# Rescheduling the next super-block's projection, split and stacking one block earlier, prefetching query tiles two blocks ahead, and issuing the row-maximum DMAs from the scalar engine's queue

A Trainium2 kernel in raw Bass, reviewed for correctness before it was run.

## The reference

~~~python
import numpy as np
import jax
import jax.numpy as jnp
def _softmax(x, axis=-1):
    return jax.nn.softmax(x, axis=axis)
def _gelu(x):
    return jax.nn.gelu(x, approximate=True)
def _silu(x):
    return jax.nn.silu(x)
def _sigmoid(x):
    return jax.nn.sigmoid(x)
def _layernorm(x, axis=-1, eps=1e-05):
    m = jnp.mean(x, axis=axis, keepdims=True)
    v = jnp.var(x, axis=axis, keepdims=True)
    return (x - m) / jnp.sqrt(v + eps)
def _scatter_add(tgt, idx, src, axis=0):
    return tgt.at[idx].add(src)
def _segment_sum(src, seg, n):
    return jax.ops.segment_sum(src, seg, n)
kernel_name = 'mk_seq_postln_d1_jaxref_r4_6c9aba'
def setup_inputs(seed: int=0):
    np.random.seed(seed)
    _w = jnp.asarray
    def _L0_attn_setup():
        import jax, jax.numpy as jnp
        import numpy as np
        D_MODEL = 256
        N_HEADS = 16
        N_GROUPS = 4
        CONTEXT_LEN = 128
        D_H = D_MODEL // N_HEADS
        GROUP_SIZE = N_HEADS // N_GROUPS
        B, S = (4, 512)
        key = jax.random.key(seed)
        ks = jax.random.split(key, 9)
        s = 0.02
        return {'x': jax.random.normal(ks[0], (B, S, D_MODEL), dtype=jnp.float32), 'Wq': jax.random.normal(ks[1], (D_MODEL, D_MODEL), dtype=jnp.float32) * s, 'bq': jax.random.normal(ks[2], (D_MODEL,), dtype=jnp.float32) * s, 'Wk': jax.random.normal(ks[3], (D_MODEL, N_GROUPS * D_H), dtype=jnp.float32) * s, 'bk': jax.random.normal(ks[4], (N_GROUPS * D_H,), dtype=jnp.float32) * s, 'Wv': jax.random.normal(ks[5], (D_MODEL, N_GROUPS * D_H), dtype=jnp.float32) * s, 'bv': jax.random.normal(ks[6], (N_GROUPS * D_H,), dtype=jnp.float32) * s, 'Wo': jax.random.normal(ks[7], (D_MODEL, D_MODEL), dtype=jnp.float32) * s, 'bo': jax.random.normal(ks[8], (D_MODEL,), dtype=jnp.float32) * s}
    _L0_attn_in = _L0_attn_setup()
    def _L0_ffn_setup():
        import jax, jax.numpy as jnp
        import numpy as np
        DIM = 256
        def _reference_tuple_inner(x, W_r, W_k, W_v, mu_r, mu_k):
            B, T, C = x.shape
            x_prev = jnp.concatenate([jnp.zeros((B, 1, C), x.dtype), x[:, :-1, :]], axis=1)
            xr = mu_r * x + (1.0 - mu_r) * x_prev
            xk = mu_k * x + (1.0 - mu_k) * x_prev
            r = jax.nn.sigmoid(jnp.einsum('btc,dc->btd', xr, W_r))
            k = jnp.einsum('btc,dc->btd', xk, W_k)
            k_act = jnp.square(jax.nn.relu(k))
            out = r * jnp.einsum('btc,dc->btd', k_act, W_v)
            new_state = x[:, -1, :]
            return (out, new_state)
        key = jax.random.key(seed)
        ks = jax.random.split(key, 6)
        B, T, C = (8, 512, DIM)
        x = jax.random.normal(ks[0], (B, T, C), dtype=jnp.float32)
        s = 1.0 / np.sqrt(C)
        W_r = jax.random.uniform(ks[1], (C, C), jnp.float32, -s, s)
        W_k = jax.random.uniform(ks[2], (C, C), jnp.float32, -s, s)
        W_v = jax.random.uniform(ks[3], (C, C), jnp.float32, -s, s)
        mu_r = jax.random.uniform(ks[4], (C,), jnp.float32)
        mu_k = jax.random.uniform(ks[5], (C,), jnp.float32)
        return {'x': x, 'W_r': W_r, 'W_k': W_k, 'W_v': W_v, 'mu_r': mu_r, 'mu_k': mu_k}
    _L0_ffn_in = _L0_ffn_setup()
    _d = {'L0_attn_x': _L0_attn_in['x'], 'L0_attn_Wq': _L0_attn_in['Wq'], 'L0_attn_bq': _L0_attn_in['bq'], 'L0_attn_Wk': _L0_attn_in['Wk'], 'L0_attn_bk': _L0_attn_in['bk'], 'L0_attn_Wv': _L0_attn_in['Wv'], 'L0_attn_bv': _L0_attn_in['bv'], 'L0_attn_Wo': _L0_attn_in['Wo'], 'L0_attn_bo': _L0_attn_in['bo'], 'L0_ffn_W_r': _L0_ffn_in['W_r'], 'L0_ffn_W_k': _L0_ffn_in['W_k'], 'L0_ffn_W_v': _L0_ffn_in['W_v'], 'L0_ffn_mu_r': _L0_ffn_in['mu_r'], 'L0_ffn_mu_k': _L0_ffn_in['mu_k']}
    _x0 = _d['L0_attn_x']
    _d['L0_attn_x'] = jax.random.normal(jax.random.fold_in(jax.random.key(seed), 1), (1, 4096, 256), dtype=_x0.dtype)
    del _x0
    return _d
def reference(L0_attn_x, L0_attn_Wq, L0_attn_bq, L0_attn_Wk, L0_attn_bk, L0_attn_Wv, L0_attn_bv, L0_attn_Wo, L0_attn_bo, L0_ffn_W_r, L0_ffn_W_k, L0_ffn_W_v, L0_ffn_mu_r, L0_ffn_mu_k):
    def _L0_attn_ref(x, Wq, bq, Wk, bk, Wv, bv, Wo, bo):
        import jax, jax.numpy as jnp
        import numpy as np
        D_MODEL = 256
        N_HEADS = 16
        N_GROUPS = 4
        CONTEXT_LEN = 128
        D_H = D_MODEL // N_HEADS
        GROUP_SIZE = N_HEADS // N_GROUPS
        B, S = (4, 512)
        b, s = (x.shape[0], x.shape[1])
        q = (x @ Wq + bq).reshape(b, s, N_GROUPS, GROUP_SIZE, D_H)
        q = jnp.transpose(q, (0, 2, 3, 1, 4))
        k = jnp.transpose((x @ Wk + bk).reshape(b, s, N_GROUPS, D_H), (0, 2, 1, 3))
        v = jnp.transpose((x @ Wv + bv).reshape(b, s, N_GROUPS, D_H), (0, 2, 1, 3))
        scores = jnp.einsum('bghqd,bgkd->bghqk', q, k) / jnp.sqrt(jnp.float32(D_H))
        i = jnp.arange(s)
        j = jnp.arange(s)
        upper = (i - CONTEXT_LEN)[:, None] >= j[None, :]
        lower = i[:, None] < j[None, :]
        mask = upper | lower
        scores = jnp.where(mask, jnp.float32(-1000000000.0), scores)
        att = jax.nn.softmax(scores, axis=-1)
        out = jnp.einsum('bghqk,bgkd->bghqd', att, v)
        out = jnp.transpose(out, (0, 3, 1, 2, 4)).reshape(b, s, D_MODEL)
        return out @ Wo + bo
    def _L0_ffn_ref(x, W_r, W_k, W_v, mu_r, mu_k):
        import jax, jax.numpy as jnp
        import numpy as np
        DIM = 256
        def _reference_tuple_inner(x, W_r, W_k, W_v, mu_r, mu_k):
            B, T, C = x.shape
            x_prev = jnp.concatenate([jnp.zeros((B, 1, C), x.dtype), x[:, :-1, :]], axis=1)
            xr = mu_r * x + (1.0 - mu_r) * x_prev
            xk = mu_k * x + (1.0 - mu_k) * x_prev
            r = jax.nn.sigmoid(jnp.einsum('btc,dc->btd', xr, W_r))
            k = jnp.einsum('btc,dc->btd', xk, W_k)
            k_act = jnp.square(jax.nn.relu(k))
            out = r * jnp.einsum('btc,dc->btd', k_act, W_v)
            new_state = x[:, -1, :]
            return (out, new_state)
        return _reference_tuple_inner(x, W_r, W_k, W_v, mu_r, mu_k)[0]
    x = L0_attn_x
    x = _layernorm(x + _L0_attn_ref(x, L0_attn_Wq, L0_attn_bq, L0_attn_Wk, L0_attn_bk, L0_attn_Wv, L0_attn_bv, L0_attn_Wo, L0_attn_bo), axis=-1)
    x = _layernorm(x + _L0_ffn_ref(x, L0_ffn_W_r, L0_ffn_W_k, L0_ffn_W_v, L0_ffn_mu_r, L0_ffn_mu_k), axis=-1)
    return x
_drawn_inputs = setup_inputs
def setup_inputs(seed=0):
    import zlib
    import numpy as np
    out = dict(_drawn_inputs(seed))
    spreads = {}
    factors = {'L0_attn_Wq': 8.0,
     'L0_attn_bq': 8.0,
     'L0_attn_Wk': 8.0,
     'L0_attn_bk': 8.0,
     'L0_attn_Wv': 5.693,
     'L0_attn_bv': 8.0,
     'L0_attn_Wo': 4.586,
     'L0_attn_bo': 2.925,
     'L0_ffn_W_r': 3.18,
     'L0_ffn_mu_r': 6.398}
    for name, (base, spread) in spreads.items():
        noise = np.random.default_rng([zlib.crc32(name.encode()), seed]).standard_normal(out[name].shape)
        drawn = base * np.exp(spread * noise) if base else spread * noise
        out[name] = jnp.asarray(drawn.astype(out[name].dtype))
    for name, factor in factors.items():
        out[name] = (out[name] * factor).astype(out[name].dtype)
    return out
~~~

## The kernel before

This version passed the check below.

Parts that the change does not touch are left out, as marked.

~~~python
from contextlib import ExitStack
import concourse.bass as bass
from concourse import mybir
F32 = mybir.dt.float32
BF16 = mybir.dt.bfloat16
ALU = mybir.AluOpType
ACT = mybir.ActivationFunctionType
AX_X = mybir.AxisListType.X
P = 128
HEADS = 16
GROUPS = 4
HPG = HEADS // GROUPS
WINDOW = 128
BLK = 128
SUB = 32
NSUB = BLK // SUB
TILE_KEYS = WINDOW + SUB
SB_BLKS = 4
SB = SB_BLKS * BLK
NTILE = GROUPS * NSUB
TPB = 3
NMAXB = -(-NTILE // TPB)
NSCORE = 2 * GROUPS
PARTS = 3
Q_PART = (0, 0, 0, 1, 1, 2)
K_PART = (0, 1, 2, 0, 1, 0)
NREP = len(Q_PART)
VCOL = 32
MASKED = -1e30
EPS = 1e-5
def attention_channel_mix(nc, x, Wq, bq, Wk, bk, Wv, bv, Wo, bo, W_r, W_k, W_v, mu_r, mu_k, out):
    S, D = x.shape[1], x.shape[2]
    DH = D // HEADS
    DKV = GROUPS * DH
    DC = D // P
    NBLK = S // BLK
    NSB = S // SB
    QCH = D // P
    NCH = QCH + 1
    ROWS = NREP * DH
    SCALE = float(DH) ** -0.5
# ... lines 42 to 45 left out
    q_dram = nc.dram_tensor("q_parts", [2, PARTS, SB_BLKS, QCH, P, BLK], BF16, kind="Internal").ap()
    k_dram = nc.dram_tensor("k_parts", [PARTS, DKV, S], BF16, kind="Internal").ap()
    SPILLS = 16 * (PARTS * QCH + 1)
    STACKS = 16 * 2 * NREP
    MAX_IN = 16 * HPG
    N_CONST = 8
    N_SMALL = 16 * (QCH * P // DH + 7)
    with ExitStack() as ctx:
        def sb(name, shape, dt=F32):
            return ctx.enter_context(nc.sbuf_tensor(name, shape, dt))
        def bank(name, dt=F32):
            return ctx.enter_context(nc.psum_tensor(name, [P, 512], dt))
        def sem(name):
            return ctx.enter_context(nc.semaphore(name))
# ... lines 60 to 183 left out
        def later(t, n):
            return not isinstance(t, int) or t >= n
        def at(j, par, d):
            return (j + d) % SB_BLKS, par ^ ((j + d) // SB_BLKS & 1)
        def stored(s, j):
# ... lines 189 to 194 left out
        def run(eng, start, step, tail=None):
# ... lines 196 to 204 left out
            for j in range(SB_BLKS, SB_BLKS + 3):
                step(NSB - 1, j, 1, project=False, maxima=False, scores=False)
            if tail:
                tail()
        def behind(t, j, scores, n):
            return later(t, n) and (scores or j - n < SB_BLKS)
        @block.sync
        def _(sp):
            def load_x(s):
                sp.dma_start(x_in[:, :, :], x_sb[s]).then_inc(s_x, 16)
            def spill_q(s, par, m):
                sp.wait_ge(s_lo, s * NCH + m + 1)
                sp.nop(nofuse=True)
                for a in range(PARTS):
                    sp.dma_start(q_dram[par, a, :, m].rearrange("j p t -> p j t"),
                                 parts[:, m, a, :].rearrange("p (j t) -> p j t", t=BLK)).then_inc(s_spill, 16)
            def spill_k(s):
                sp.wait_ge(s_lo, s * NCH + NCH)
                sp.nop(nofuse=True)
                sp.dma_start(k_dram[:, :, bass.ds(s * SB, SB)].rearrange("a p t -> p a t"),
                             parts[0:DKV, QCH]).then_inc(s_spill, 16)
            def stack_q(s, par, rep):
                if rep == 0:
                    sp.wait_ge(s_spill, s * SPILLS + 16 * PARTS * QCH)
                    sp.nop(nofuse=True)
                    if later(s, 2):
                        sp.wait_ge(s_score, scored(s * SB_BLKS - SB_BLKS - 1, NSCORE - 1))
                        sp.nop(nofuse=True)
                sp.dma_start(qs[rep * DH:(rep + 1) * DH, par].rearrange("d j (m x) g t -> d (j m) (x g t)", m=QCH),
                             q_dram[par, Q_PART[rep]].rearrange("j m (d y) t -> d (j m) (y t)", d=DH)
                             ).then_inc(s_stack, 16)
            def stack_k(s, par, rep):
                if rep == 0:
                    sp.wait_ge(s_spill, s * SPILLS + SPILLS)
                    sp.nop(nofuse=True)
                src = k_dram[K_PART[rep]].rearrange("(g d) t -> d g t", d=DH)
                if not later(s, 1):
                    sp.dma_start(ks[rep * DH:(rep + 1) * DH, par, :, WINDOW:], src[:, :, 0:SB]).then_inc(s_stack, 16)
                else:
                    sp.dma_start(ks[rep * DH:(rep + 1) * DH, par],
                                 src[:, :, bass.ds(s * SB - WINDOW, WINDOW + SB)]).then_inc(s_stack, 16)
            def max_in(t, j, par):
                sp.wait_ge(s_maxrow, t + 1)
                sp.nop(nofuse=True)
                for h in range(HPG):
                    sp.dma_start(qs[ROWS:ROWS + PARTS, par, j, h].rearrange("a g t -> a (g t)"),
                                 max_rows[0:PARTS * NTILE, j % 2, h * SUB:(h + 1) * SUB]).then_inc(s_maxin, 16)
            def store(t, buf):
                sp.wait_ge(s_out, t + 1)
                sp.nop(nofuse=True)
                sp.dma_start(out_blk[t], out_t[:, buf]).then_inc(s_store[buf], 16)
            def start():
                load_x(0)
                sp.dma_start(wq_raw[:, :, :], Wq.rearrange("(c p) n -> p c n", p=P)).then_inc(s_wqkv, 16)
                sp.dma_start(wqkv[:, :, D:D + DKV], Wk.rearrange("(c p) n -> p c n", p=P)).then_inc(s_wqkv, 16)
                sp.dma_start(wqkv[:, :, D + DKV:], Wv.rearrange("(c p) n -> p c n", p=P)).then_inc(s_wqkv, 16)
                sp.dma_start(wo[:, :, :], Wo.rearrange("(c p) n -> p c n", p=P)).then_inc(s_wo, 16)
                for n, w in enumerate((W_r, W_k, W_v)):
                    sp.dma_start(w_raw[:, n], w.rearrange("(c p) n -> p c n", p=P)).then_inc(s_wffn, 16)
                sp.wait_ge(s_const, N_CONST)
                sp.nop(nofuse=True)
                for h in range(1, HPG):
                    sp.dma_start(edge_f[h * SUB:(h + 1) * SUB], edge_f[0:SUB]).then_inc(s_edge, 16)
                    sp.dma_start(first_f[h * SUB:(h + 1) * SUB], first_f[0:SUB]).then_inc(s_edge, 16)
                for m in range(QCH):
                    spill_q(0, 0, m)
                for rep in range(NREP):
                    stack_q(0, 0, rep)
                spill_k(0)
                for rep in range(NREP):
                    stack_k(0, 0, rep)
                max_in(0, 0, 0)
            def step(s, j, par, project, maxima, scores):
                t = s * SB_BLKS + j
                if project and j == 0:
                    sp.wait_ge(s_xtr, s * DC + DC)
                    sp.nop(nofuse=True)
                    sp.wait_ge(s_xbo, s + 1)
                    sp.nop(nofuse=True)
                    load_x(s + 1)
                if project and j == 1:
                    for m in range(QCH):
                        spill_q(s + 1, 1 - par, m)
                    for rep in range(NREP // 2):
                        stack_q(s + 1, 1 - par, rep)
                if project and j == 2:
                    for rep in range(NREP // 2, NREP):
                        stack_q(s + 1, 1 - par, rep)
                    spill_k(s + 1)
                    for rep in range(NREP):
                        stack_k(s + 1, 1 - par, rep)
                if behind(t, j, scores, 3):
                    store(t - 3, (j - 3) % 2)
                if maxima:
                    jn, pn = at(j, par, 1)
                    max_in(t + 1, jn, pn)
            def tail():
                for buf in range(2):
                    sp.wait_ge(s_store[buf], 16 * (NBLK // 2) + 1)
                    sp.nop(nofuse=True)
            run(sp, start, step, tail)
        @block.gpsimd
        def _(pool):
            def x_plus_bo(s, par):
                pool.wait_ge(s_x, s * 16 + 16)
                nc.gpsimd.tensor_tensor(x_bo[:, par], x_in[:, :, :],
                                        bo_b[:, :].unsqueeze(1).to_broadcast([P, SB_BLKS, D]), ALU.add).then_inc(s_xbo, 1)
            def rest_of(s, m):
                pool.wait_ge(s_hi, s * NCH + m + 1)
                nc.gpsimd.tensor_tensor(rest[:, m], proj[:, m], parts[:, m, 0], ALU.subtract).then_inc(s_rest, 1)
            def mask(t, i, buf):
                pool.wait_ge(s_exp, scored(t, i))
                pool.nop(nofuse=True)
                v = probs[:, buf, i].rearrange("p (h q) -> p h q", q=BLK)
                sign = 1 if i % 2 else -1
                nc.gpsimd.affine_select(out=v, in_=v, compare_op=ALU.is_ge if i % 2 else ALU.is_gt, fill=0.0,
                                        base=0, pattern=[[0, HPG], [sign, BLK]],
                                        channel_multiplier=-sign).then_inc(s_prob, 1)
            def rstd(u, var, out_, ready, steps, done):
                pool.wait_ge(ready, u * steps + steps)
                nc.gpsimd.tensor_tensor(out_[:, :], var[:, :], minus_half[:, :], ALU.pow).then_inc(done, 1)
            def start():
                nc.gpsimd.memset(ident[:, :], 0.0).then_inc(s_const, 1)
                nc.gpsimd.memset(edge_f[0:SUB], 0.0).then_inc(s_const, 1)
                nc.gpsimd.memset(first_f[0:SUB], 0.0).then_inc(s_const, 1)
                nc.gpsimd.memset(minus_half[:, :], -0.5).then_inc(s_const, 1)
                pool.wait_ge(s_const, 4)
                nc.gpsimd.affine_select(out=ident[:, :], in_=ident[:, :], compare_op=ALU.not_equal, fill=1.0, base=0,
                                        pattern=[[-1, P]], channel_multiplier=1).then_inc(s_ident, 1)
                nc.gpsimd.affine_select(out=edge_f[0:SUB, 0], in_=edge_f[0:SUB, 0], compare_op=ALU.is_gt, fill=MASKED,
                                        base=0, pattern=[[1, SUB]], channel_multiplier=-1).then_inc(s_const, 1)
                nc.gpsimd.affine_select(out=edge_f[0:SUB, 1], in_=edge_f[0:SUB, 1], compare_op=ALU.is_ge, fill=MASKED,
                                        base=0, pattern=[[-1, SUB]], channel_multiplier=1).then_inc(s_const, 1)
                nc.gpsimd.affine_select(out=first_f[0:SUB], in_=first_f[0:SUB], compare_op=ALU.is_ge, fill=MASKED,
                                        base=-WINDOW, pattern=[[SUB, NSUB], [1, TILE_KEYS]],
                                        channel_multiplier=0).then_inc(s_const, 1)
                pool.wait_ge(s_const, 7)
                nc.gpsimd.affine_select(out=first_f[0:SUB, :, WINDOW:], in_=first_f[0:SUB, :, WINDOW:],
                                        compare_op=ALU.is_ge, fill=MASKED, base=0, pattern=[[0, NSUB], [-1, SUB]],
                                        channel_multiplier=1).then_inc(s_const, 1)
                pool.wait_ge(s_small, N_SMALL)
                x_plus_bo(0, 0)
                for m in range(NCH):
                    rest_of(0, m)
            def step(s, j, par, project, maxima, scores):
                t = s * SB_BLKS + j
                if behind(t, j, scores, 3):
                    rstd(t - 3, var2, rstd2, s_ln2, 3, s_rstd2)
                for i in range(NSCORE):
                    if scores and (i % 2 or later(t, 1)):
                        mask(t, i, j % 2)
                    if i == 2 and behind(t, j, scores, 2):
                        u, un = (j - 2) % 2, t - 2
                        pool.wait_ge(s_x2t, un + 1)
                        if later(un, 1):
                            pool.wait_ge(s_x2p, un)
                        nc.gpsimd.tensor_tensor(diff[:, :, :], x2_t[:, u, :, 1:], x2_t[:, u, :, 0:BLK],
                                                ALU.subtract).then_inc(s_diff, 1)
                    if i == 5 and behind(t, j, scores, 2):
                        pool.wait_ge(s_relu, t - 1)
                        nc.gpsimd.tensor_tensor(act_k[:, :, :], relu_k[:, :, :], relu_k[:, :, :],
                                                ALU.mult).then_inc(s_act_k, 1)
                    if project and j == 1 and i in (2, 4, 6):
                        rest_of(s + 1, i // 2 - 1)
                    if project and j == 2 and i == 0:
                        if later(s, 1):
                            pool.wait_ge(s_y1, s * SB_BLKS)
                        x_plus_bo(s + 1, 1 - par)
                if behind(t, j, scores, 1):
                    rstd(t - 1, var1, rstd1, s_ln1, 3, s_rstd1)
            run(pool, start, step)
        @block.scalar
        def _(act):
            def x_t_copy(s, c):
                act.wait_ge(s_xtr, s * DC + c + 1)
                if later(s, 1):
                    act.wait_ge(s_proj, s * NCH)
                nc.scalar.copy(x_t[:, c], proj_ps[:, 0:SB]).then_inc(s_xt, 1)
            def proj_copy(s, m):
                act.wait_ge(s_proj, s * NCH + m + 1)
                if later(s, 1):
                    act.wait_ge(s_lo, s * NCH - NCH + m + 1)
                    if m == QCH:
                        act.wait_ge(s_vtr, s)
                nc.scalar.activation(proj[:, m], proj_ps[:, 0:SB], ACT.Identity,
                                     bias=bias_qkv[:, m:m + 1]).then_inc(s_pcp, 1)
            def max_row_copy(t, j):
                act.wait_ge(s_maxtr, t + 1)
                if later(t, 2):
                    act.wait_ge(s_maxin, t * MAX_IN - MAX_IN)
                nc.scalar.copy(max_rows[0:PARTS * NTILE, j % 2],
                               max_ps[0][0:PARTS * NTILE, 0:P // 2].bitcast(BF16)).then_inc(s_maxrow, 1)
            def exps(t, i, buf):
                act.wait_ge(s_score, scored(t, i))
                if i <= 1 and later(t, 2):
                    act.wait_ge(s_av, t - 1)
                nc.scalar.activation(probs[:, buf, i], score_ps[i % 2][:, :], ACT.Exp, scale=SCALE).then_inc(s_exp, 1)
            def start():
                bq_v = bq.rearrange("(g m h d o) -> m h g d o", g=GROUPS, m=QCH, d=DH, o=1)
                step_d = P // DH
                for m in range(QCH):
                    for hg in range(step_d):
                        act.dma_start(bias_qkv[hg:hg + step_d * (DH - 1) + 1:step_d, m:m + 1],
                                      bq_v[m, hg // GROUPS, hg % GROUPS]).then_inc(s_small, 16)
                act.dma_start(bias_qkv[0:DKV, QCH:], bk.rearrange("(p c) -> p c", c=1)).then_inc(s_small, 16)
                act.dma_start(bias_qkv[DKV:P, QCH:], bv.rearrange("(p c) -> p c", c=1)).then_inc(s_small, 16)
                for w, vec in enumerate((mu_r, mu_k)):
                    for c in range(DC):
                        act.dma_start(mu[:, w, c:c + 1], vec[c * P:(c + 1) * P].rearrange("(p o) -> p o", o=1)).then_inc(s_small, 16)
                act.dma_start(bo_b[:, :], bo.rearrange("(o n) -> o n", o=1).to_broadcast([P, D])).then_inc(s_small, 16)
                x_t_copy(0, 0)
                x_t_copy(0, 1)
                act.wait_ge(s_small, N_SMALL)
                for m in range(NCH):
                    proj_copy(0, m)
                for n in range(3):
                    for c in range(DC):
                        act.wait_ge(s_wtr, DC * n + c + 1)
                        nc.scalar.copy(w_t[:, n, c], (gen0, gen1)[c][:, 0:D]).then_inc(s_wcp, 1)
                max_row_copy(0, 0)
            def step(s, j, par, project, maxima, scores):
                t = s * SB_BLKS + j
                for i in range(NSCORE):
                    if scores and (i % 2 or later(t, 1)):
                        exps(t, i, j % 2)
                    if project and j == 0 and i in (3, 4):
                        x_t_copy(s + 1, i - 3)
                    if project and j == 0 and i == 6:
                        proj_copy(s + 1, 0)
                    if project and j == 1 and i in (0, 2):
                        proj_copy(s + 1, i // 2 + 1)
                    if i == 1 and behind(t, j, scores, 2):
                        act.wait_ge(s_x2tr, t - 1)
                        if later(t, 4):
                            act.wait_ge(s_mix, (t - 3) * 4)
                        nc.scalar.copy(x2_t[:, (j - 2) % 2, :, 1:],
                                       gen0[:, 0:DC * BLK].rearrange("p (c q) -> p c q", q=BLK)).then_inc(s_x2t, 1)
                    if i == 3 and maxima:
                        max_row_copy(t + 1, j + 1)
                    if i == 3 and behind(t, j, scores, 1):
                        act.wait_ge(s_av, t)
                        nc.scalar.copy(att_t[:, :], av_ps[:, :]).then_inc(s_att_t, 1)
                    if i == 4 and behind(t, j, scores, 2):
                        act.wait_ge(s_r, t - 1)
                        nc.scalar.activation(tanh_r[:, :], gen1[:, 0:D], ACT.Tanh, scale=0.5).then_inc(s_tanh, 1)
                        act.wait_ge(s_k, t - 1)
                        nc.scalar.activation(relu_k[:, :, :], gen0[:, 0:DC * BLK].rearrange("p (c q) -> p c q", q=BLK),
                                             ACT.Relu).then_inc(s_relu, 1)
                    if i == 5 and behind(t, j, scores, 1):
                        act.wait_ge(s_ctr, t)
                        nc.scalar.copy(att_c[:, :, :],
                                       gen0[:, 0:D].rearrange("p (c q) -> p c q", q=BLK)).then_inc(s_att_c, 1)
            run(act, start, step)
        @block.vector
        def _(dve):
            def hi(s, m):
                dve.wait_ge(s_pcp, s * NCH + m + 1)
                if later(s, 1):
                    dve.wait_ge(s_spill, s * SPILLS)
                nc.vector.tensor_copy(parts[:, m, 0], proj[:, m]).then_inc(s_hi, 1)
            def mid_lo(s, m):
                dve.wait_ge(s_rest, s * NCH + m + 1)
                nc.vector.tensor_copy(parts[:, m, 1], rest[:, m]).then_inc(s_mid, 1)
                dve.wait_ge(s_mid, s * NCH + m + 1)
                nc.vector.tensor_tensor(parts[:, m, 2], rest[:, m], parts[:, m, 1], ALU.subtract).then_inc(s_lo, 1)
            def val_copy(s, par):
                dve.wait_ge(s_vtr, s + 1)
                if later(s, 2):
                    dve.wait_ge(s_av, s * SB_BLKS - 3)
                nc.vector.tensor_copy(vals[:, par, :, :, 0:DH],
                                      proj_ps[:, 0:SB].rearrange("p (j x g d) -> p j x g d", x=2, g=GROUPS, d=DH)[:, :, 1]
                                      ).then_inc(s_val, 1)
            def tile_q(t, s, j, par):
                if j == 0:
                    dve.wait_ge(s_stack, s * STACKS + STACKS)
                nc.vector.tensor_copy(q_tiles[:, j % 2].rearrange("r n (h q) -> r n h q", q=SUB),
                                      qs[0:ROWS, par, j].rearrange("r h g (n q) -> r (g n) h q", q=SUB)
                                      ).then_inc(s_tiles, 1)
            def tile_max(t, i):
                n = min(TPB, NTILE - TPB * i)
                dve.wait_ge(s_maxsc, t * NMAXB + i + 1)
                nc.vector.tensor_reduce(neg_max[:, TPB * i:TPB * i + n],
                                        max_ps[i % 2][:, 0:n * TILE_KEYS].rearrange("p (n k) -> p n k", k=TILE_KEYS),
                                        AX_X, ALU.max, negate=True).then_inc(s_max, 1)
            def cut_max(t, j):
                mp = max_parts[:, j % 2]
# ... lines 491 to 498 left out
            def moments(u, y, y_done, stats, mv, var, done):
                dve.wait_ge(y_done, u + 1)
                nc.vector.bn_stats(stats[:, :], y[:, :]).then_inc(done, 1)
                dve.wait_ge(done, u * 3 + 1)
                dve.nop(nofuse=True)
                nc.vector.bn_aggr(mv[:, :], stats[:, :]).then_inc(done, 1)
                dve.wait_ge(done, u * 3 + 2)
                nc.vector.tensor_scalar(var[:, :], mv[:, 1:2], EPS, None, ALU.add).then_inc(done, 1)
            def start():
                dve.wait_ge(s_wqkv, 48)
                for c in range(DC):
                    for m in range(QCH):
# ... lines 511 to 513 left out
                        ).then_inc(s_wqp, 1)
                nc.vector.memset(ks[ROWS:P], 1.0).then_inc(s_zero, 1)
                nc.vector.memset(ks[0:ROWS, 0, :, 0:WINDOW], 0.0).then_inc(s_zero, 1)
                nc.vector.memset(vals[:, :, :, :, DH:DH + 1], 1.0).then_inc(s_zero, 1)
                nc.vector.memset(vals[:, :, :, :, DH + 1:], 0.0).then_inc(s_zero, 1)
# ... lines 519 to 522 left out
                nc.vector.tensor_copy(ident_b[:, :], ident[:, :]).then_inc(s_masks, 1)
                for m in range(NCH):
                    hi(0, m)
                    if m:
                        mid_lo(0, m - 1)
                mid_lo(0, NCH - 1)
                val_copy(0, 0)
                dve.wait_ge(s_edge, 16 * 2 * (HPG - 1))
                for n in range(TPB):
                    nc.vector.tensor_copy(edge_mask[:, n], edge_f[:, :, :]).then_inc(s_masks, 1)
                nc.vector.tensor_copy(first_mask[:, :, :], first_f[:, :, :]).then_inc(s_masks, 1)
                tile_q(0, 0, 0, 0)
                for i in range(NMAXB):
                    tile_max(0, i)
                cut_max(0, 0)
            def step(s, j, par, project, maxima, scores):
                t = s * SB_BLKS + j
                f1, f2, f3 = (behind(t, j, scores, n) for n in (1, 2, 3))
                jv, pv = at(j, par, -1)
                u2 = (j - 2) % 2
                for i in range(NSCORE):
                    if maxima and i == 0:
                        jn, pn = at(j, par, 1)
                        tile_q(t + 1, s if j < SB_BLKS - 1 else s + 1, jn, pn)
                    if maxima and i < NMAXB // 2:
                        tile_max(t + 1, 2 * i)
                        tile_max(t + 1, 2 * i + 1)
                    if i == 0 and f2:
                        dve.wait_ge(s_rstd1, t - 1)
                        if later(t, 4):
                            dve.wait_ge(s_x2tr, t - 3)
                            dve.wait_ge(s_y2, t - 3)
                        nc.vector.tensor_scalar(x2[:, u2], y1[:, :], mv1[:, 0:1], rstd1[:, 0:1],
                                                ALU.subtract, ALU.mult).then_inc(s_x2, 1)
                        if later(t, 3):
                            dve.wait_ge(s_x2t, t - 2)
                            nc.vector.tensor_copy(x2_t[:, u2, :, 0:1],
                                                  x2_t[:, 1 - u2, :, BLK:BLK + 1]).then_inc(s_x2p, 1)
                    if i == 1 and f3:
                        dve.wait_ge(s_rstd2, t - 2)
                        if later(t, 5):
                            dve.wait_ge(s_store[(j - 3) % 2], stored(s, j))
                        nc.vector.tensor_scalar(out_t[:, (j - 3) % 2], y2[:, :], mv2[:, 0:1], rstd2[:, 0:1],
                                                ALU.subtract, ALU.mult).then_inc(s_out, 1)
                    if project and j == 1 and i in (1, 3, 5, 7):
                        if i > 1:
                            mid_lo(s + 1, i // 2 - 1)
                        if i < 7:
                            hi(s + 1, i // 2)
                    if project and j == 1 and i == 6:
                        val_copy(s + 1, 1 - par)
                    if i == 2 and f2:
                        dve.wait_ge(s_diff, t - 1)
                        for w in range(2):
                            if later(t, 3):
                                dve.wait_ge(s_k if w else s_r, t - 2)
                            for c in range(DC):
                                nc.vector.scalar_tensor_tensor(
                                    out=mix[:, w, c], in0=diff[:, c], scalar=mu[:, w, c:c + 1],
                                    in1=x2_t[:, u2, c, 0:BLK], op0=ALU.mult, op1=ALU.add).then_inc(s_mix, 1)
                    if i == 4 and f1:
                        dve.wait_ge(s_atr, t)
                        acc = gen1[:, :].rearrange("p (h g v) -> p h g v", h=HPG, v=VCOL)
                        rc = recip[:, :].rearrange("p (h g v) -> p h g v", h=HPG, v=1)
                        nc.vector.reciprocal(rc, acc[:, :, :, DH:DH + 1]).then_inc(s_recip, 1)
                        dve.wait_ge(s_recip, t)
                        if later(t, 2):
                            dve.wait_ge(s_ctr, t - 1)
                        nc.vector.tensor_tensor(att[:, :].rearrange("p (g h v) -> p h g v", g=GROUPS, v=DH),
                                                acc[:, :, :, 0:DH], rc.to_broadcast([P, HPG, GROUPS, DH]),
                                                ALU.mult).then_inc(s_att, 1)
                    if i == 2 and maxima:
                        cut_max(t + 1, j + 1)
                    if i == 6 and f2:
                        dve.wait_ge(s_v, t - 1)
                        dve.wait_ge(s_tanh, t - 1)
                        nc.vector.scalar_tensor_tensor(out=gated[:, :], in0=tanh_r[:, :], scalar=1.0,
                                                       in1=gen1[:, 0:D], op0=ALU.add, op1=ALU.mult).then_inc(s_gated, 1)
                        dve.wait_ge(s_gated, t - 1)
                        nc.vector.scalar_tensor_tensor(out=y2[:, :], in0=gated[:, :], scalar=0.5,
                                                       in1=x2[:, u2], op0=ALU.mult, op1=ALU.add).then_inc(s_y2, 1)
                        moments(t - 2, y2, s_y2, stats2, mv2, var2, s_ln2)
                    if i == 7 and f1:
                        dve.wait_ge(s_wo_ps, t)
                        if not later(t, 5):
                            dve.wait_ge(s_xbo, 1)
                        else:
                            dve.wait_ge(s_xbo, s + 1 if j else s)
                        nc.vector.tensor_tensor(y1[:, :], gen0[:, 0:D], x_bo[:, pv, jv], ALU.add).then_inc(s_y1, 1)
                        moments(t - 1, y1, s_y1, stats1, mv1, var1, s_ln1)
            run(dve, start, step)
        @block.tensor
        def _(pe):
            def x_turn(s, c):
                if c == 0:
                    pe.wait_ge(s_x, s * 16 + 16)
                    if later(s, 1):
                        pe.wait_ge(s_val, s)
                else:
                    pe.wait_ge(s_xt, s * DC + 1)
                for b in range(SB_BLKS):
                    ins = nc.tensor.transpose(proj_ps[:, b * BLK:(b + 1) * BLK], x_in[:, b, c * P:(c + 1) * P],
                                              ident[:, :])
                ins.then_inc(s_xtr, 1)
            def project_chunk(s, m):
                if m == 0:
                    pe.wait_ge(s_xt, s * DC + DC)
                else:
                    pe.wait_ge(s_pcp, s * NCH + m)
                for c in range(DC):
                    ins = nc.tensor.matmul(proj_ps[:, 0:SB], wqkv[:, c, m * P:(m + 1) * P], x_t[:, c],
                                           start=(c == 0), stop=(c == DC - 1))
                ins.then_inc(s_proj, 1)
            def v_turn(s):
                pe.wait_ge(s_pcp, s * NCH + NCH)
                for b in range(SB_BLKS):
                    ins = nc.tensor.transpose(proj_ps[:, b * BLK:(b + 1) * BLK],
                                              proj[:, QCH, b * BLK:(b + 1) * BLK], ident[:, :])
                ins.then_inc(s_vtr, 1)
            def max_scores(t, j, par, i):
                if i == 0:
                    pe.wait_ge(s_tiles, t + 1)
                    if later(t, 1):
                        pe.wait_ge(s_maxrow, t)
                elif i >= 2 or later(t, 1):
                    pe.wait_ge(s_max, t * NMAXB + i - 1)
# ... lines 649 to 670 left out
            def score(t, j, par, i):
                g = i // 2
                if i == 0 or (i == 1 and not later(t, 1)):
                    pe.wait_ge(s_maxin, t * MAX_IN + MAX_IN)
                if later(t, 1):
                    pe.wait_ge(s_exp, scored(t, i) - 2)
# ... lines 677 to 679 left out
                nc.tensor.matmul(score_ps[i % 2][:, :].rearrange("p (h q) -> p h q", q=BLK),
                                 ks[0:ROWS + PARTS, par, g, k0:k0 + BLK], qs[0:ROWS + PARTS, par, j, :, g, :],
                                 start=True, stop=True).then_inc(s_score, 1)
            def values(t, j, par):
                pe.wait_ge(s_prob, scored(t, NSCORE - 1))
# ... lines 685 to 687 left out
                for half in halves:
                    jk, pk = at(j, par, half - 1)
                    for g in range(GROUPS):
                        ins = nc.tensor.matmul(av_ps[g * VCOL:(g + 1) * VCOL, :], vals[:, pk, jk, g, :],
                                               probs[:, j % 2, 2 * g + half], start=(half == halves[0]),
                                               stop=(half == 1), skip_group_check=True)
                ins.then_inc(s_av, 1)
            def start():
                pe.wait_ge(s_ident, 1)
                x_turn(0, 0)
                x_turn(0, 1)
                pe.wait_ge(s_wqkv, 48)
                pe.wait_ge(s_wqp, DC * QCH)
                for m in range(NCH):
                    project_chunk(0, m)
                v_turn(0)
                pe.wait_ge(s_wffn, 48)
# ... lines 705 to 719 left out
            def step(s, j, par, project, maxima, scores):
                t = s * SB_BLKS + j
                f1, f2 = (behind(t, j, scores, n) for n in (1, 2))
                jn, pn = at(j, par, 1)
                jv, pv = at(j, par, -1)
                u2 = (j - 2) % 2
                for i in range(NSCORE):
                    if scores and (i % 2 or later(t, 1)):
                        score(t, j, par, i)
                    if maxima and i < NMAXB // 2:
                        max_scores(t + 1, jn, pn, 2 * i)
                        max_scores(t + 1, jn, pn, 2 * i + 1)
                    if project and j == 0 and i in (3, 4):
                        x_turn(s + 1, i - 3)
                    if project and j == 0 and i == 6:
                        project_chunk(s + 1, 0)
                    if project and j == 1 and i in (0, 2):
                        project_chunk(s + 1, i // 2 + 1)
                    if project and j == 1 and i == 4:
                        v_turn(s + 1)
                    if i == 1 and f2:
                        pe.wait_ge(s_x2, t - 1)
                        for c in range(DC):
                            ins = nc.tensor.transpose(gen0[:, c * BLK:(c + 1) * BLK], x2[:, u2, c * P:(c + 1) * P],
                                                      ident[:, :])
                        ins.then_inc(s_x2tr, 1)
                    if i == 2 and f1:
                        values(t - 1, jv, pv)
                    if i == 3 and f2:
                        pe.wait_ge(s_mix, (t - 2) * 4 + 2)
                        if later(t, 3):
# ... lines 751 to 762 left out
                    if i == 4 and f1:
                        pe.wait_ge(s_att_t, t)
                        if f2:
                            pe.wait_ge(s_tanh, t - 1)
                        for h in range(HPG):
                            ins = nc.tensor.transpose(gen1[:, h * P:(h + 1) * P], att_t[:, h * BLK:(h + 1) * BLK],
                                                      ident[:, :])
# ... lines 770 to 795 left out
_INS = ['L0_attn_x', 'L0_attn_Wq', 'L0_attn_bq', 'L0_attn_Wk', 'L0_attn_bk', 'L0_attn_Wv', 'L0_attn_bv', 'L0_attn_Wo',
        'L0_attn_bo', 'L0_ffn_W_r', 'L0_ffn_W_k', 'L0_ffn_W_v', 'L0_ffn_mu_r', 'L0_ffn_mu_k']
def kernel(**inputs):
# ... lines 799 to 803 left out
    for name in _INS:
        a = np.ascontiguousarray(inputs[name])
        arrays[f"in_{name}"] = a
        args.append(nc.dram_tensor(f"in_{name}", a.shape, mybir.dt.from_np(a.dtype), kind="ExternalInput").ap())
    shape = inputs['L0_attn_x'].shape
    args.append(nc.dram_tensor("out_0", shape, F32, kind="ExternalOutput").ap())
# ... lines 810 to 813 left out
~~~

## The change

The change takes latency off the path that prepares the next super-block of the fused attention and channel-mix kernel. Transposes, projections and the three-way bf16 split now run mostly inside block 0 of the current super-block, so the sync queue can do all spilling and stacking in block 1. Query tiles are built two blocks ahead at the end of a step, which lets the maximum matmuls start at once. The small row-maximum DMAs are issued by the scalar engine, which produces those rows, so they no longer queue behind the sync engine's bulk transfers.

~~~diff
--- before.py
+++ after.py
@@ -242,14 +242,8 @@
                     sp.dma_start(ks[rep * DH:(rep + 1) * DH, par, :, WINDOW:], src[:, :, 0:SB]).then_inc(s_stack, 16)
                 else:
                     sp.dma_start(ks[rep * DH:(rep + 1) * DH, par],
                                  src[:, :, bass.ds(s * SB - WINDOW, WINDOW + SB)]).then_inc(s_stack, 16)
-            def max_in(t, j, par):
-                sp.wait_ge(s_maxrow, t + 1)
-                sp.nop(nofuse=True)
-                for h in range(HPG):
-                    sp.dma_start(qs[ROWS:ROWS + PARTS, par, j, h].rearrange("a g t -> a (g t)"),
-                                 max_rows[0:PARTS * NTILE, j % 2, h * SUB:(h + 1) * SUB]).then_inc(s_maxin, 16)
             def store(t, buf):
                 sp.wait_ge(s_out, t + 1)
                 sp.nop(nofuse=True)
                 sp.dma_start(out_blk[t], out_t[:, buf]).then_inc(s_store[buf], 16)
@@ -272,9 +266,8 @@
                     stack_q(0, 0, rep)
                 spill_k(0)
                 for rep in range(NREP):
                     stack_k(0, 0, rep)
-                max_in(0, 0, 0)
             def step(s, j, par, project, maxima, scores):
                 t = s * SB_BLKS + j
                 if project and j == 0:
                     sp.wait_ge(s_xtr, s * DC + DC)
@@ -284,21 +277,15 @@
                     load_x(s + 1)
                 if project and j == 1:
                     for m in range(QCH):
                         spill_q(s + 1, 1 - par, m)
-                    for rep in range(NREP // 2):
-                        stack_q(s + 1, 1 - par, rep)
-                if project and j == 2:
-                    for rep in range(NREP // 2, NREP):
+                    for rep in range(NREP):
                         stack_q(s + 1, 1 - par, rep)
                     spill_k(s + 1)
                     for rep in range(NREP):
                         stack_k(s + 1, 1 - par, rep)
                 if behind(t, j, scores, 3):
                     store(t - 3, (j - 3) % 2)
-                if maxima:
-                    jn, pn = at(j, par, 1)
-                    max_in(t + 1, jn, pn)
             def tail():
                 for buf in range(2):
                     sp.wait_ge(s_store[buf], 16 * (NBLK // 2) + 1)
                     sp.nop(nofuse=True)
@@ -363,10 +350,10 @@
                     if i == 5 and behind(t, j, scores, 2):
                         pool.wait_ge(s_relu, t - 1)
                         nc.gpsimd.tensor_tensor(act_k[:, :, :], relu_k[:, :, :], relu_k[:, :, :],
                                                 ALU.mult).then_inc(s_act_k, 1)
-                    if project and j == 1 and i in (2, 4, 6):
-                        rest_of(s + 1, i // 2 - 1)
+                    if project and j == 0 and i >= 5:
+                        rest_of(s + 1, i - 5)
                     if project and j == 2 and i == 0:
                         if later(s, 1):
                             pool.wait_ge(s_y1, s * SB_BLKS)
                         x_plus_bo(s + 1, 1 - par)
@@ -393,8 +380,13 @@
                 if later(t, 2):
                     act.wait_ge(s_maxin, t * MAX_IN - MAX_IN)
                 nc.scalar.copy(max_rows[0:PARTS * NTILE, j % 2],
                                max_ps[0][0:PARTS * NTILE, 0:P // 2].bitcast(BF16)).then_inc(s_maxrow, 1)
+            def max_in(t, j, par):
+                act.wait_ge(s_maxrow, t + 1)
+                for h in range(HPG):
+                    act.dma_start(qs[ROWS:ROWS + PARTS, par, j, h].rearrange("a g t -> a (g t)"),
+                                 max_rows[0:PARTS * NTILE, j % 2, h * SUB:(h + 1) * SUB]).then_inc(s_maxin, 16)
             def exps(t, i, buf):
                 act.wait_ge(s_score, scored(t, i))
                 if i <= 1 and later(t, 2):
                     act.wait_ge(s_av, t - 1)
@@ -421,27 +413,28 @@
                     for c in range(DC):
                         act.wait_ge(s_wtr, DC * n + c + 1)
                         nc.scalar.copy(w_t[:, n, c], (gen0, gen1)[c][:, 0:D]).then_inc(s_wcp, 1)
                 max_row_copy(0, 0)
+                max_in(0, 0, 0)
             def step(s, j, par, project, maxima, scores):
                 t = s * SB_BLKS + j
                 for i in range(NSCORE):
                     if scores and (i % 2 or later(t, 1)):
                         exps(t, i, j % 2)
-                    if project and j == 0 and i in (3, 4):
-                        x_t_copy(s + 1, i - 3)
-                    if project and j == 0 and i == 6:
-                        proj_copy(s + 1, 0)
-                    if project and j == 1 and i in (0, 2):
-                        proj_copy(s + 1, i // 2 + 1)
+                    if project and j == 0 and i in (2, 3):
+                        x_t_copy(s + 1, i - 2)
+                    if project and j == 0 and i in (4, 5, 6):
+                        proj_copy(s + 1, i - 4)
                     if i == 1 and behind(t, j, scores, 2):
                         act.wait_ge(s_x2tr, t - 1)
                         if later(t, 4):
                             act.wait_ge(s_mix, (t - 3) * 4)
                         nc.scalar.copy(x2_t[:, (j - 2) % 2, :, 1:],
                                        gen0[:, 0:DC * BLK].rearrange("p (c q) -> p c q", q=BLK)).then_inc(s_x2t, 1)
                     if i == 3 and maxima:
                         max_row_copy(t + 1, j + 1)
+                    if i == 4 and maxima:
+                        max_in(t + 1, *at(j, par, 1))
                     if i == 3 and behind(t, j, scores, 1):
                         act.wait_ge(s_av, t)
                         nc.scalar.copy(att_t[:, :], av_ps[:, :]).then_inc(s_att_t, 1)
                     if i == 4 and behind(t, j, scores, 2):
@@ -531,8 +524,9 @@
                 for n in range(TPB):
                     nc.vector.tensor_copy(edge_mask[:, n], edge_f[:, :, :]).then_inc(s_masks, 1)
                 nc.vector.tensor_copy(first_mask[:, :, :], first_f[:, :, :]).then_inc(s_masks, 1)
                 tile_q(0, 0, 0, 0)
+                tile_q(1, 0, 1, 0)
                 for i in range(NMAXB):
                     tile_max(0, i)
                 cut_max(0, 0)
             def step(s, j, par, project, maxima, scores):
@@ -540,11 +534,8 @@
                 f1, f2, f3 = (behind(t, j, scores, n) for n in (1, 2, 3))
                 jv, pv = at(j, par, -1)
                 u2 = (j - 2) % 2
                 for i in range(NSCORE):
-                    if maxima and i == 0:
-                        jn, pn = at(j, par, 1)
-                        tile_q(t + 1, s if j < SB_BLKS - 1 else s + 1, jn, pn)
                     if maxima and i < NMAXB // 2:
                         tile_max(t + 1, 2 * i)
                         tile_max(t + 1, 2 * i + 1)
                     if i == 0 and f2:
@@ -563,14 +554,15 @@
                         if later(t, 5):
                             dve.wait_ge(s_store[(j - 3) % 2], stored(s, j))
                         nc.vector.tensor_scalar(out_t[:, (j - 3) % 2], y2[:, :], mv2[:, 0:1], rstd2[:, 0:1],
                                                 ALU.subtract, ALU.mult).then_inc(s_out, 1)
-                    if project and j == 1 and i in (1, 3, 5, 7):
-                        if i > 1:
-                            mid_lo(s + 1, i // 2 - 1)
-                        if i < 7:
-                            hi(s + 1, i // 2)
-                    if project and j == 1 and i == 6:
+                    if project and j == 0 and i >= 5:
+                        if i > 5:
+                            mid_lo(s + 1, i - 6)
+                        hi(s + 1, i - 5)
+                    if project and j == 1 and i == 0:
+                        mid_lo(s + 1, NCH - 1)
+                    if project and j == 1 and i == 3:
                         val_copy(s + 1, 1 - par)
                     if i == 2 and f2:
                         dve.wait_ge(s_diff, t - 1)
                         for w in range(2):
@@ -601,8 +593,11 @@
                         dve.wait_ge(s_gated, t - 1)
                         nc.vector.scalar_tensor_tensor(out=y2[:, :], in0=gated[:, :], scalar=0.5,
                                                        in1=x2[:, u2], op0=ALU.mult, op1=ALU.add).then_inc(s_y2, 1)
                         moments(t - 2, y2, s_y2, stats2, mv2, var2, s_ln2)
+                    if i == 7 and maxima and (project or j < SB_BLKS - 2):
+                        jn, pn = at(j, par, 2)
+                        tile_q(t + 2, s if j < SB_BLKS - 2 else s + 1, jn, pn)
                     if i == 7 and f1:
                         dve.wait_ge(s_wo_ps, t)
                         if not later(t, 5):
                             dve.wait_ge(s_xbo, 1)
@@ -728,15 +723,13 @@
                         score(t, j, par, i)
                     if maxima and i < NMAXB // 2:
                         max_scores(t + 1, jn, pn, 2 * i)
                         max_scores(t + 1, jn, pn, 2 * i + 1)
-                    if project and j == 0 and i in (3, 4):
-                        x_turn(s + 1, i - 3)
-                    if project and j == 0 and i == 6:
-                        project_chunk(s + 1, 0)
-                    if project and j == 1 and i in (0, 2):
-                        project_chunk(s + 1, i // 2 + 1)
-                    if project and j == 1 and i == 4:
+                    if project and j == 0 and i in (2, 3):
+                        x_turn(s + 1, i - 2)
+                    if project and j == 0 and i in (4, 5, 6):
+                        project_chunk(s + 1, i - 4)
+                    if project and j == 0 and i == 7:
                         v_turn(s + 1)
                     if i == 1 and f2:
                         pe.wait_ge(s_x2, t - 1)
                         for c in range(DC):
~~~

## The check

The check is the build for the chip, then a run in the instruction-level simulator with its race detector on. The run must end, and the outputs must be finite and agree with the reference within bounds. The ways it can end:

A. it passes
B. a data race: two accesses to the same memory (SBUF, PSUM or DRAM) that nothing orders, a PSUM bank conflict among them
C. a semaphore race: a wait that different increments can meet, or an increment or clear that is not ordered with a wait and can change what the wait sees
D. deadlock or hang: instructions wait on each other for ever, whether the build finds the cycle, the simulator stops, or the run times out
E. NaN or inf turns up in an output or on the way
F. wrong values: finite, but they differ from the reference by more than the check allows
G. a read of memory that was never written or still holds another tile's data, or an access out of bounds
H. the build refuses the kernel: no space, an operand or instruction that the hardware rules do not allow, or a check of the builder such as low-precision accumulation
I. the chip stops the program with an error

## The review, before the run

Riskiest areas first. Values used: NCH=3, SPILLS=112, STACKS=192, MAX_IN=64, NMAXB=6.

**max_in on the scalar queue.**
- RAW on `max_rows`: `act.wait_ge(s_maxrow, t + 1)` precedes the four DMAs, so the copy has completed and not merely been dispatched.
- WAR on `max_rows`: `max_row_copy` still waits `t * MAX_IN - MAX_IN`, so the transfer for t-2 has landed.
- WAR on `qs[96:99]`: SP's `s_score` wait used to cover this. ACT has now waited `s_score` in `exps` for every earlier block, including t-8.
- `s_maxin` is unambiguous. `max_in(t+1)` follows `exps(t, 3)`, whose score needs `s_maxin >= 64(t+1)`, so two blocks' increments never mix.

**q_tiles, two slots.** `tile_q(t+2)` at step t, i=7 overwrites the slot read by `max_scores(t)` in step t-1. DVE has already passed `tile_max(t, 5)`, which waits `s_maxsc >= 6t+6`. The count is 2 in start, 4 in each of 7 projecting super-blocks, and 2 in the last, giving 32. The guard `project or j < SB_BLKS - 2` drops exactly the two nonexistent blocks. For j=2 the target has jn=0, so the `s_stack` wait of `192(s+2)` runs there; j=3 inherits it.

**parts, rest, proj.** `hi(s+1, m)` waits `s_spill >= 112(s+1)`; `spill_k(s)` was issued in step (s-1, 1). `proj_copy` keeps its `s_lo` and `s_vtr` waits. The three `rest_of` calls at i=5,6,7 match `hi` at 5,6,7. `mid_lo` runs at 6, 7 and next-step 0, so `s_lo` still rises in the order m=0,1,2.

**proj_ps bank.** The chain x_turn, x_t_copy, x_turn, x_t_copy, three project/copy pairs, v_turn, val_copy is ordered by `s_xtr`, `s_xt`, `s_proj`, `s_pcp`, `s_vtr` and `s_val`, all unchanged.

**vals.** `val_copy` at (s,1), i=3 waits `s_av >= 4s+1`, produced by PE at i=2 of that step. No cycle.

**ks, qs, q_dram.** All stacking stays behind `stack_q`'s wait for the last score of super-block s-1. `spill_q` follows `s_lo`, which follows DVE's `s_stack` wait.

**Deadlock at j=0.**
- PE x_turn at 2,3 pairs with ACT copies at 2,3; chunks at 4,5,6 pair with copies at 4,5,6; v_turn at 7 needs the copy at 6.
- ACT's `x_t_copy(s+1, 1)` comes before `max_row_copy` in i=3, so the `s_xt` wait of PE's chunk 0 does not depend on the maximum transpose.
- That transpose is in hidden lines. It must precede PE's i=4 `s_att_t` wait, because ACT's att_t copy follows `max_row_copy`. It therefore precedes chunk 1.
- ACT's tanh at i=4 follows `proj_copy(0)`; PE issues chunk 0 before waiting `s_tanh`.
- Pool does `act_k` before `rest_of(0)` at i=5, so the V matmul is not held by the split.
- DVE's `s_stack` wait at (s,2), i=7 needs the stacking in SP step (s,1), which needs DVE only up to (s,1), i=0.
- `out_t` reuse needs a store from two SP steps earlier; nothing closes a loop.

**Start.** `tile_q(1,0,1,0)` follows the `s_stack >= 192` wait on the same engine and fills the other slot. `max_in(0,0,0)` follows `max_row_copy(0, 0)`.

**Numerics.** Arithmetic, shapes and dtypes are the same. ACT is already a legal DMA issuer; the Trainium skill's "DMA: Bandwidth & Descriptors" puts SP and ACT on the same hardware path.

**Least trusted place.** Every SP wait before a DMA is followed by `sp.nop(nofuse=True)`, while the new ACT `max_in` drops it. Its wait value may be register-held in the loop and can fuse with the DMA. Affine_select in `mask` and `bn_aggr` also keep such nops, so the build may object, or the detector may credit the wait only to the first of the four DMAs. No shown line proves the nop is needed: issue is in order, and the sequencer holds the wait.

A 0.62, B 0.10, C 0.03, D 0.06, E 0.01, F 0.03, G 0.01, H 0.13, I 0.01

Forecast: A

## The result

The version passed the check.

## An earlier try

An earlier version of this change deadlocked:

~~~text
DeadlockException: Deadlock detected!
simulate(): machine quiescent with 15 timeline(s) still parked — deadlock:
  core 0 I-1552: parked on SemWait { wait: SyncWait { sync_type: semaphore, id: 132, ant_name: Some("s_score"), wait_mode: sem_ge_reg, wait_value: None, wait_reg: Some("Activation_tmp_1528") }, receive_overhead_ns: 8 }
  core 0 I-1554: parked on DeviceAcquire { device: Engine { engine: Activation, component: WAIT_STAGE }, role: OTHER, parts: DeviceParts { mask: 65535, mode: 0 } }
  core 0 I-243: parked on SemWait { wait: SyncWait { sync_type: semaphore, id: 163, ant_name: Some("s_out"), wait_mode: sem_ge_reg, wait_value: None, wait_reg: Some("SP_tmp_240") }, receive_overhead_ns: 0 }
  core 0 I-2603: parked on SemWait { wait: SyncWait { sync_type: semaphore, id: 135, ant_name: Some("s_av"), wait_mode: sem_ge_reg, wait_value: None, wait_reg: Some("DVE_tmp_2600") }, receive_overhead_ns: 7 }
  core 0 I-2605: parked on DeviceAcquire { device: Engine { engine: DVE, component: WAIT_STAGE }, role: OTHER, parts: DeviceParts { mask: 65535, mode: 0 } }
[cut]
~~~

From that version to this one:

~~~diff
--- before.py
+++ after.py
@@ -555,18 +555,19 @@
                             dve.wait_ge(s_store[(j - 3) % 2], stored(s, j))
                         nc.vector.tensor_scalar(out_t[:, (j - 3) % 2], y2[:, :], mv2[:, 0:1], rstd2[:, 0:1],
                                                 ALU.subtract, ALU.mult).then_inc(s_out, 1)
                     if project and j == 0 and i >= 5:
                         if i > 5:
                             mid_lo(s + 1, i - 6)
                         hi(s + 1, i - 5)
                     if project and j == 1 and i == 0:
                         mid_lo(s + 1, NCH - 1)
+                    if project and j == 1 and i == 3:
                         val_copy(s + 1, 1 - par)
                     if i == 2 and f2:
                         dve.wait_ge(s_diff, t - 1)
                         for w in range(2):
                             if later(t, 3):
                                 dve.wait_ge(s_k if w else s_r, t - 2)
                             for c in range(DC):
                                 nc.vector.scalar_tensor_tensor(
                                     out=mix[:, w, c], in0=diff[:, c], scalar=mu[:, w, c:c + 1],
~~~

## Which parts matter

Each of these was run through the same check:

- the change without its part at lines 246 to 276 (from `def max_in(t, j, par):`) of the kernel before: failed with a data race ("RaceCondition: Single-core race (core 0) / WRITE(qs) without proper synchronization with prior op WRITE(qs) that updates s_maxin to 16, but this WRITE only waited on s_maxin >= 0. Both are SDMA packets (numbered per (queue, engine) ring, over the whole run, in the order their producers registered them): prior is packets on HWDGE queue of Activation (qActDynamicHW) engines 0,1,2 (#23 on engine 0); current is packets on HWDGE queue of SP (qSPDynamicHW) engines 0,1,2 (#33 on engine 0): different DMA queues, and nothing but a waited semaphore orders packets ")

## Why

**val_copy on the vector engine.** The earlier try decides this place. There `val_copy(s + 1, 1 - par)` stood directly after `mid_lo(s + 1, NCH - 1)` at `project and j == 1 and i == 0`.

With t = 4s+1, its wait `dve.wait_ge(s_av, s * SB_BLKS - 3)`, called with s+1, asks for 4s+1 = t. That increment comes from `values(t-1, jv, pv)`, which PE issues at i=2 of the same step.

In PE's code order at i=2, `max_scores(t + 1, jn, pn, 2 * i)` stands before `values`. Its wait `pe.wait_ge(s_max, t * NMAXB + i - 1)` asks for 6(t+1)+3 when i is 4. The third maximum of block t+1 is `tile_max(t + 1, 2)`, which DVE issues at i=1, behind the `val_copy` at i=0. DVE waited for PE and PE for DVE.

The printed parks agree: DVE on `s_av`, and SP on `s_out`, whose increment is at DVE's i=1. ACT on `s_score` fits `exps(t, 3)`, whose score PE issues at i=3. PE's own entry is cut, and the trace names no trip.

In the passing version the copy is at i=3. DVE has then issued all six `tile_max(t + 1, ...)` at i=0 to 2, so PE reaches `values`. At i=1 the copy would still stand after `tile_max` 2 and 3, which cover both of PE's `s_max` waits at i=2 (6(t+1)+3 and +4). That placement was not run.

**max_in on the ACT queue.** `act.wait_ge(s_maxrow, t + 1)` orders the four reads of `max_rows` after the copy. `max_row_copy` still waits `s_maxin` before using a buffer again. Rows 96 to 98 of `qs` for block t+1 were last read by the scores of block t-7. ACT waited for those scores in `exps`. SP's stacking writes only rows 0 to 95.

The run without lines 246 to 276 kept the SP definition and SP's `max_in(0, 0, 0)` in `start`, beside the new ACT one. Both queues then wrote the same `qs` rows, and the detector reported WRITE against WRITE. Moving the DMAs therefore required deleting SP's call in `start`. SP's calls in `step` were already gone in that run.

The dropped `nop(nofuse=True)` did no harm in this check: the passing run built, and no race was found at these DMAs.

**q_tiles two blocks ahead.** There are two slots, chosen by `j % 2`. `tile_q(t + 2, ...)` at i=7 of step t overwrites the slot that `max_scores(t)` read in step t-1 (in `start` for t=0). DVE passed `tile_max(t, 5)` there, which waited `s_maxsc` ≥ 6t+6.

PE's `pe.wait_ge(s_tiles, t + 1)` still counts correctly because `start` now makes tiles 0 and 1. Without `tile_q(1, 0, 1, 0)`, PE in step 0 would wait for `s_tiles` ≥ 2 before its maximum matmuls for block 1. DVE's i=0 `tile_max(1, 0)` would wait for those matmuls, and DVE's next tile comes only at i=7. That would be a deadlock (not run).

**Split and spill buffers.** `hi(s+1, m)` waits `s_spill` ≥ 112(s+1), all spills of super-block s. `proj_copy` waits the matching old `s_lo`. `rest_of` at i=5, 6, 7 pairs with `hi` at 5, 6, 7. `stack_q` keeps its `s_score` guard.

**Not settled.** No run isolates the earlier projection, the single-block stacking or the tile prefetch, and none shows how much slack those placements have. Of PE's code, lines 649 to 670, 677 to 679, 685 to 687, 705 to 719, 751 to 762 and 770 to 795 are left out, so any waits there rest on the pass alone.

## On a chip

The pass does not show that the new order is faster on a chip, nor how close the chip's Exp and Tanh tables come to the reference; nothing shown measures either. For `max_in` without a nop, the Trainium skill's "DMA: Bandwidth & Descriptors" states that a DMA's semaphore wait is taken on the issuing sequencer before dispatch, which supports the ordering on the chip.

## The review in hindsight

The forecast of A was right. The step that decided it is "`val_copy` at (s,1), i=3 waits `s_av >= 4s+1`, produced by PE at i=2 of that step. No cycle." The waiter, value and producer are all correct, and this is where the earlier try hung.

"No cycle" is right too; what the review does not print is the walk along PE's waits up to its i=2. That walk leads through `max_scores(t + 1, jn, pn, 2 * i)` to DVE's `tile_max` at i=1. It shows that the placement works only because the copy comes after that point, and that the same line at i=0 deadlocks.

The review instead gave its least trust to the missing nop on the ACT queue and put 0.13 on H and 0.10 on B. The passing run shows the nop was not needed for this check. The `max_in` and `q_tiles` paragraphs named the right waits. The `qs` argument, that ACT's `exps` replaces SP's `s_score` wait, was worked out correctly.

## What to carry to other kernels

When a wait moves earlier in one engine's program, find the increment's place in the producer's program. Then list every wait the producer passes before it, and check that none depends, directly or through another engine, on an instruction now behind the moved wait. In the earlier try here, moving a copy from i=0 to i=3 of one step was the whole difference between a deadlock and a pass. When DMAs move to another engine's queue, remove every old issue, the one in the prologue included: two DMAs on the SP and ACT queues that write the same rows, on one queue or on two, need a waited semaphore to order them.
